# A change to a kernel

A Trainium2 kernel in Tile. Each change is traced through the code before it is run; then its result is given, and at the end why.

## The inputs

From the reference program:

~~~python
kernel_name = 'mk_conv_attn_hybrid_d4_conv_nhwc96_4543e3'
~~~

The reference program's inputs, by name, type and shape:

~~~text
x: float32 [4, 64, 64, 96]
L0_conv_in_proj_w: float32 [384, 96]
L0_conv_conv_w: float32 [192, 1, 3, 3]
L0_conv_conv_b: float32 [192]
L0_conv_x_proj_w: float32 [4, 38, 192]
L0_conv_dt_w: float32 [4, 192, 6]
L0_conv_dt_b: float32 [4, 192]
L0_conv_A_logs: float32 [768, 16]
L0_conv_Ds: float32 [768]
L0_conv_ln_w: float32 [192]
L0_conv_ln_b: float32 [192]
L0_conv_out_proj_w: float32 [96, 192]
L1_conv_in_proj_w: float32 [384, 96]
L1_conv_conv_w: float32 [192, 1, 3, 3]
L1_conv_conv_b: float32 [192]
L1_conv_x_proj_weight: float32 [4, 38, 192]
L1_conv_dt_projs_weight: float32 [4, 192, 6]
L1_conv_dt_projs_bias: float32 [4, 192]
L1_conv_A_logs: float32 [768, 16]
L1_conv_Ds: float32 [768]
L1_conv_ln_gamma: float32 [192]
L1_conv_ln_beta: float32 [192]
L1_conv_out_proj_w: float32 [96, 192]
L2_attn_Wqkv: float32 [96, 288]
L2_attn_bqkv: float32 [288]
L2_attn_Wff: float32 [96, 96]
L2_attn_bff: float32 [96]
L2_ffn_W1: float32 [384, 96]
L2_ffn_b1: float32 [384]
L2_ffn_W2: float32 [96, 384]
L2_ffn_b2: float32 [96]
L3_attn_Wqkv: float32 [96, 288]
L3_attn_bqkv: float32 [288]
L3_attn_Wff: float32 [96, 96]
L3_attn_bff: float32 [96]
L3_ffn_W1: float32 [384, 96]
L3_ffn_b1: float32 [384]
L3_ffn_W2: float32 [96, 384]
L3_ffn_b2: float32 [96]
~~~

## The kernel

This version passes the check below.

~~~python
from contextlib import ExitStack
import concourse.bass as bass
import concourse.tile as tile
from concourse import mybir
from concourse.masks import make_identity
from concourse._compat import with_exitstack
F32 = mybir.dt.float32
F16 = mybir.dt.float16
BF16 = mybir.dt.bfloat16
F8 = mybir.dt.float8e5
AF = mybir.ActivationFunctionType
ALU = mybir.AluOpType
C = 96
D = 192
N = 16
R = 6
K = 4
HW = 64
L = HW * HW
T = 512
NT = L // T
TB = 1024
NTB = L // TB
J = 3
NG = 2
GN = N // NG
POOL_N = ()
@with_exitstack
def kernel_body(ctx: ExitStack, tc: tile.TileContext, ins, out, layers=(0, 1, 2, 3)):
    nc = tc.nc
    NB = out.shape[0]
    wp = ctx.enter_context(tc.tile_pool(name="wp", bufs=1))
    big = ctx.enter_context(tc.tile_pool(name="big", bufs=1))
    sp = ctx.enter_context(tc.tile_pool(name="sp", bufs=1))
    ps = ctx.enter_context(tc.tile_pool(name="ps", bufs=1, space=bass.MemoryType.PSUM))
    dr = ctx.enter_context(tc.tile_pool(name="dr", bufs=1, space=bass.MemoryType.DRAM))
    def st(shape, dtype, tag, bufs, name=None):
        return sp.tile(shape, dtype, tag=tag, name=name or tag, bufs=bufs)
    def psB():
        return ps.tile([128, TB], F32, tag="psB", name="psB", bufs=2)
    def psY():
        return ps.tile([128, TB], F32, tag="psY", name="psY", bufs=1)
    def psM(shape):
        return ps.tile(shape, F32, tag="psM", name="psM", bufs=2)
    def rep(shape, name):
        return st(shape, F32, "rep", 10, name)
    def flow(shape, name, dtype=F32):
        return st(shape, dtype, "flow", 6, name)
    def raw(shape, name):
        return st(shape, F32, "raw", 2, name)
    def small(shape, name, dtype=F32):
        return st(shape, dtype, name, 2, name)
    ident = wp.tile([128, 128], F32, tag="ident", name="ident")
    make_identity(nc, ident)
    mhalf = wp.tile([128, 32], F32, tag="mhalf", name="mhalf")
    nc.vector.memset(mhalf, -0.5)
    gmat = wp.tile([C, C], F32, tag="gmat", name="gmat")
    nc.sync.dma_start(gmat, ins["c_gmat"])
    hmask = wp.tile([C, C], F32, tag="hmask", name="hmask")
    nc.sync.dma_start(hmask, ins["c_hmask"])
    m32 = small([128, 32], "m32")
    nc.vector.tensor_add(m32, ident[:, 0:32], ident[:, 32:64])
    nc.vector.tensor_add(m32, m32, ident[:, 64:96])
    nc.vector.tensor_add(m32, m32, ident[:, 96:128])
    sel = wp.tile([96, N, 128], BF16, tag="sel", name="sel")
    for i in range(2):
        nc.vector.tensor_copy(
            sel[:, :, 64 * i : 64 * i + 64],
            m32[0:96, N * i : N * i + N].unsqueeze(2).broadcast_to([96, N, 64]),
        )
    def load(name, shape, src, tag):
        t = wp.tile(shape, F32, tag=tag, name=tag)
        nc.sync.dma_start(t, src)
        return t
    def conv_weights(li):
        p = f"L{li}_"
        w = {}
        win = wp.tile([C, 2 * D], F32, tag="win", name="win")
        nc.sync.dma_start(win, ins[p + "win"])
        w["win"] = win
        w["wf"] = []
        for lo, hi in ((0, 5), (5, 9)):
            wf = rep([C, hi - lo, D], "wf")
            nc.sync.dma_start(wf, ins[p + "cw"][lo:hi].partition_broadcast(C))
            nc.vector.tensor_mul(wf, wf, win[:, 0:D].unsqueeze(1).broadcast_to([C, hi - lo, D]))
            w["wf"].extend(wf[:, tap, :] for tap in range(hi - lo))
        for name, cols in (("cb", 1), ("lnw", 1), ("lnb", 1), ("dtb", K), ("ds", K)):
            t = wp.tile([128, J, cols], F32, tag=name, name=name)
            for i in range(2):
                nc.sync.dma_start(t[64 * i : 64 * i + 64], ins[p + name].rearrange("(j c) k -> c j k", c=64))
            w[name] = t
        ow = wp.tile([128, J, C], F32, tag="ow", name="ow")
        a = wp.tile([128, K, J, N], F32, tag="a_", name="a_")
        for i in range(2):
            nc.sync.dma_start(ow[64 * i : 64 * i + 64], ins[p + "ow"].rearrange("(j c) o -> c j o", c=64))
            for k in range(K):
                nc.sync.dma_start(
                    a[64 * i : 64 * i + 64, k], ins[p + "alog"][k].rearrange("(j c) n -> c j n", c=64)
                )
        w["ow"] = ow
        nc.scalar.activation(a, a, AF.Exp)
        nc.vector.tensor_scalar_mul(a, a, -1.0)
        w["a"] = a
        xp = wp.tile([128, K, J, 76], F32, tag="xp", name="xp")
        nc.gpsimd.memset(xp, 0.0)
        dtw = wp.tile([76, K, J, 128], F32, tag="dtw", name="dtw")
        nc.gpsimd.memset(dtw[64:76], 0.0)
        for i in range(2):
            for j in range(J):
                src = ins[p + "xp"][64 * j : 64 * j + 64]
                rows = slice(64 * i, 64 * i + 64)
                nc.sync.dma_start(xp[rows, :, j, 16 * i : 16 * i + 16], src[:, :, R : R + N])
                nc.sync.dma_start(xp[rows, :, j, 32 + 16 * i : 48 + 16 * i], src[:, :, R + N :])
                nc.sync.dma_start(xp[rows, :, j, 64 + 6 * i : 70 + 6 * i], src[:, :, 0:R])
                nc.sync.dma_start(
                    dtw[64 + 6 * i : 70 + 6 * i, :, j, 64 * i : 64 * i + 64],
                    ins[p + "dtw"][:, :, 64 * j : 64 * j + 64],
                )
        w["xp"], w["dtw"] = xp, dtw
        dsum = wp.tile([128, J, 1], F32, tag="dsum", name="dsum")
        nc.vector.reduce_sum(dsum, w["ds"], axis=mybir.AxisListType.X)
        dg = wp.tile([128, J, 128], F32, tag="dg", name="dg")
        for j in range(J):
            nc.vector.tensor_scalar_mul(dg[:, j, :], ident, dsum[:, j, :])
        w["dg"] = dg
        return w
    def mlp_weights(li):
        p = f"L{li}_"
        w = {}
        for name, cols in (("qkv", 3 * C), ("ff", C)):
            t = wp.tile([C + 1, cols], F32, tag=p + name, name=p + name)
            nc.sync.dma_start(t[0:C], ins[p + "w" + name])
            nc.sync.dma_start(t[C : C + 1], ins[p + "b" + name])
            w[name] = t
        def quantized(name, src, shape):
            t = raw(shape, "wq")
            nc.sync.dma_start(t, src)
            q = wp.tile(shape, F8, tag=p + name, name=p + name)
            nc.vector.tensor_copy(q, t, saturate=False)
            return q
        w["w1"] = quantized("w1", ins[p + "w1"], [C, 4 * C])
        w["w2"] = quantized("w2", ins[p + "w2"].rearrange("(m p) c -> p m c", p=128), [128, 3, C])
        b1 = quantized("b1", ins[p + "b1"], [128, 3])
        b2 = quantized("b2", ins[p + "b2"].partition_broadcast(128), [128, C])
        for name, q in (("b1f", b1), ("b2f", b2)):
            t = wp.tile(q.shape, F32, tag=p + name, name=p + name)
            nc.vector.tensor_copy(t, q)
            w[name] = t
        return w
    W = {li: mlp_weights(li) for li in layers if li >= 2}
    def rsqrt(var, n, m, eps):
        t = small([n, m], "rs")
        nc.vector.tensor_scalar_add(t, var, eps)
        r = small([n, m], "rstd")
        nc.gpsimd.tensor_tensor(r, t, mhalf[0:n, 0:m], ALU.pow)
        return r
    def group_norm(x):
        stats = small([C, NT, 6], "gst")
        for t in range(NTB):
            xb = raw([C, TB], "xb")
            nc.sync.dma_start(xb, x[:, t * TB : (t + 1) * TB])
            for s in range(2):
                nc.vector.bn_stats(stats[:, 2 * t + s, :], xb[:, s * T : (s + 1) * T])
        mv = small([C, 2], "gmv")
        nc.vector.bn_aggr(mv, stats)
        pm = psM([C, 1])
        nc.tensor.matmul(pm, gmat, mv[:, 0:1], start=True, stop=True)
        mean = small([C, 1], "gmean")
        nc.vector.tensor_copy(mean, pm)
        dev = small([C, 1], "gdev")
        nc.vector.tensor_sub(dev, mv[:, 0:1], mean)
        nc.vector.tensor_mul(dev, dev, dev)
        nc.vector.tensor_add(dev, dev, mv[:, 1:2])
        pv = psM([C, 1])
        nc.tensor.matmul(pv, gmat, dev, start=True, stop=True)
        scale = rsqrt(pv, C, 1, 1e-5)
        shift = small([C, 1], "gshift")
        nc.vector.scalar_tensor_tensor(shift, mean, -1.0, scale, ALU.mult, ALU.mult)
        return scale, shift
    def conv_stage(w, xin, xc, zg):
        norms = [group_norm(x) for x in xin]
        rows = T // HW
        for t in range(NT):
            pads = []
            for i in range(2):
                r0, r1 = t * rows - 1, (t + 1) * rows + 1
                lo, hi = max(r0, 0), min(r1, HW)
                xb = rep([C, rows + 2, HW], "xr")
                nc.sync.dma_start(
                    xb[:, lo - r0 : hi - r0, :],
                    xin[i][:, lo * HW : hi * HW].rearrange("p (r c) -> p r c", c=HW),
                )
                pad = rep([C, rows + 2, HW + 2], "pad")
                nc.gpsimd.memset(pad[:, :, 0:1], 0.0)
                nc.gpsimd.memset(pad[:, :, HW + 1 : HW + 2], 0.0)
                if lo > r0:
                    nc.gpsimd.memset(pad[:, 0, 1 : HW + 1], 0.0)
                if hi < r1:
                    nc.gpsimd.memset(pad[:, rows + 1, 1 : HW + 1], 0.0)
                nc.vector.tensor_scalar(
                    pad[:, lo - r0 : hi - r0, 1 : HW + 1], xb[:, lo - r0 : hi - r0, :],
                    norms[i][0], norms[i][1], ALU.mult, ALU.add,
                )
                pads.append(pad)
            for j in range(J):
                p = psB()
                for tap in range(9):
                    for i in range(2):
                        nc.tensor.matmul(
                            p[64 * i : 64 * i + 64, 0:T], w["wf"][tap][:, 64 * j : 64 * j + 64],
                            pads[i][:, tap // 3 : tap // 3 + rows, tap % 3 : tap % 3 + HW],
                            start=(tap == 0), stop=(tap == 8),
                        )
                for i in range(2):
                    nc.tensor.matmul(
                        p[64 * i : 64 * i + 64, T:], w["win"][:, D + 64 * j : D + 64 * j + 64],
                        pads[i][:, 1 : 1 + rows, 1 : 1 + HW], start=True, stop=True,
                    )
                xo = flow([128, T], "xo")
                nc.scalar.activation(xo, p[:, 0:T], AF.Silu, bias=w["cb"][:, j, :])
                nc.sync.dma_start(xc[j][:, t * T : (t + 1) * T], xo)
                zo = flow([128, T], "zo")
                nc.scalar.activation(zo, p[:, T:], AF.Silu)
                nc.sync.dma_start(zg[j][:, t * T : (t + 1) * T], zo)
    def scan_stage(li, w, xc, y):
        def pieces(k, t):
            if li == 0:
                if k in (0, 2):
                    tt = t if k == 0 else NTB - 1 - t
                    img = lambda v: v[:, tt * TB : (tt + 1) * TB]
                    return img, [(lambda v: v if k == 0 else v[:, ::-1], lambda o: o)]
                cols = TB // HW
                tt = t if k == 1 else NTB - 1 - t
                img = lambda v: v.rearrange("p (h w) -> p h w", w=HW)[:, :, tt * cols : (tt + 1) * cols]
                def view(v):
                    v = v.rearrange("p h w -> p w h")
                    return v if k == 1 else v[:, ::-1, ::-1]
                return img, [(view, lambda o: o.rearrange("p (w h) -> p w h", h=HW))]
            img = lambda v: v[:, t * TB : (t + 1) * TB]
            if k == 0:
                return img, [(lambda v: v, lambda o: o)]
            s = 1 << k
            n = TB // (s * HW)
            def by_row(r):
                return (
                    lambda v: v.rearrange("p (a i b j) -> p i a b j", i=s, j=s, b=HW // s)[:, r],
                    lambda o: o.rearrange("p (a b i j) -> p i a b j", i=s, j=s, b=HW // s)[:, r],
                )
            def by_band(a):
                return (
                    lambda v: v.rearrange("p (a i b j) -> p a b i j", i=s, j=s, b=HW // s)[:, a],
                    lambda o: o.rearrange("p (a b i j) -> p a b i j", i=s, j=s, b=HW // s)[:, a],
                )
            return img, [by_row(r) for r in range(s)] if s < n else [by_band(a) for a in range(n)]
        def prepare(k, t):
            img, views = pieces(k, t)
            xs = []
            for j in range(J):
                xt = st([128, TB], F32, f"xs{j}", 1)
                if k == 0:
                    nc.sync.dma_start(xt, img(xc[j]))
                else:
                    r = raw([128, TB], "xraw")
                    rv = r
                    if li == 0 and k in (1, 3):
                        rv = r.rearrange("p (h w) -> p h w", h=HW)
                    nc.sync.dma_start(rv, img(xc[j]))
                    for src, dst in views:
                        nc.scalar.copy(dst(xt), src(rv))
                xs.append(xt)
            parts = [st([96, TB], BF16, f"sp{s}", 2) for s in "BC"]
            dts = raw([76, TB], "dts")
            for s in range(2):
                ss = slice(s * T, (s + 1) * T)
                pp = psM([76, T])
                for j in range(J):
                    nc.tensor.matmul(pp, w["xp"][:, k, j, :], xs[j][:, ss], start=(j == 0), stop=(j == J - 1))
                nc.scalar.copy(dts[64:76, ss], pp[64:76])
                cut = st([64, 3, T], BF16, "cut", 1)
                rest = raw([64, T], "rest")
                nc.scalar.copy(cut[:, 0, :], pp[0:64])
                nc.vector.tensor_sub(rest, pp[0:64], cut[:, 0, :])
                nc.scalar.copy(cut[:, 1, :], rest)
                nc.gpsimd.tensor_sub(cut[:, 2, :], rest, cut[:, 1, :])
                for q in range(3):
                    for v in range(2):
                        nc.sync.dma_start(parts[v][32 * q : 32 * q + 32, ss], cut[32 * v : 32 * v + 32, q, :])
            deltas = [st([128, TB], F32, f"delta{j}", 2) for j in range(J)]
            for j in range(J):
                for s in range(2):
                    ss = slice(s * T, (s + 1) * T)
                    pd = psM([128, T])
                    nc.tensor.matmul(pd, w["dtw"][64:76, k, j, :], dts[64:76, ss], start=True, stop=True)
                    steps = nc.scalar.activation(deltas[j][:, ss], pd, AF.Softplus, bias=w["dtb"][:, j, k : k + 1])
            dus = []
            for j in range(J):
                du = st([128, TB], F32, f"du{j}", 1)
                nc.gpsimd.tensor_mul(du, deltas[j], xs[j])
                dus.append(du)
            return xs, parts, deltas, dus, views, img
        blocks = [(k, t) for k in range(K) for t in range(NTB)]
        ready = prepare(*blocks[0])
        state = None
        for at, (k, t) in enumerate(blocks):
            (xs, parts, deltas, dus, views, img), ready = ready, None
            before, state = (None if t == 0 else state), None
            if t < NTB - 1:
                state = st([128, J * N], F32, "state", 2)
            for g in range(NG):
                states = range(g * GN, (g + 1) * GN)
                crep, brep = {}, {}
                for n in states:
                    for v, reps in ((1, crep), (0, brep)):
                        if v == 0 and n not in POOL_N:
                            continue
                        reps[n] = rep([128, TB], "crep" if v else "brep")
                        for s in range(2):
                            ss = slice(s * T, (s + 1) * T)
                            pc = psM([128, T])
                            nc.tensor.matmul(pc, sel[:, n, :], parts[v][:, ss], start=True, stop=True)
                            nc.scalar.copy(reps[n][:, ss], pc)
                for j in range(J):
                    py = psY()
                    if k == 0 and g == 0:
                        for s in range(2):
                            ss = slice(s * T, (s + 1) * T)
                            nc.tensor.matmul(py[:, ss], w["dg"][:, j, :], xs[j][:, ss], start=True, stop=False)
                    for n in states:
                        scale = w["a"][:, k, j, n : n + 1]
                        pb = psB()
                        if n in POOL_N:
                            a, bu = pb, flow([128, TB], "bu")
                            nc.scalar.activation(a, deltas[j], AF.Exp, scale=scale)
                            nc.gpsimd.tensor_mul(bu, dus[j], brep[n])
                        else:
                            a, bu = flow([128, TB], "a"), pb
                            nc.scalar.activation(a, deltas[j], AF.Exp, scale=scale)
                            for s in range(2):
                                ss = slice(s * T, (s + 1) * T)
                                nc.tensor.matmul(pb[:, ss], sel[:, n, :], parts[0][:, ss], start=True, stop=True)
                            nc.vector.tensor_mul(bu, pb, dus[j])
                        h = bu if n in POOL_N else a
                        c = j * N + n
                        nc.vector.tensor_tensor_scan(
                            h, a, bu, 0.0 if before is None else before[:, c : c + 1], ALU.mult, ALU.add
                        )
                        if state is not None:
                            nc.scalar.copy(state[:, c : c + 1], h[:, TB - 1 : TB])
                        nc.gpsimd.tensor_mul(h, h, crep[n])
                        for s in range(2):
                            ss = slice(s * T, (s + 1) * T)
                            nc.tensor.matmul(
                                py[:, ss], ident, h[:, ss],
                                start=(n == states[0] and not (k == 0 and g == 0)), stop=(n == states[-1]),
                            )
                    yb = img(y[j])
                    for src, dst in views:
                        yv = src(yb)
                        if k == 0 and g == 0:
                            nc.vector.tensor_copy(yv, dst(py))
                        else:
                            nc.vector.tensor_add(yv, dst(py), yv)
                if g == 0 and at + 1 < len(blocks):
                    ready = prepare(*blocks[at + 1])
    def tail_stage(w, y, zg, xin, xout):
        for t in range(NT):
            tt = slice(t * T, (t + 1) * T)
            pb = [psB(), psB()]
            pbs = [pb[0][:, 0:T], pb[0][:, T:], pb[1][:, 0:T]]
            for q in range(4):
                tok = slice(t * T + q * 128, t * T + (q + 1) * 128)
                pt = psM([128, 2, D])
                for j in range(J):
                    nc.tensor.transpose(pt[:, :, 64 * j : 64 * j + 64], y[j][:, tok], ident)
                mv = small([128, 2, 2], "ymv")
                for i in range(2):
                    ys = small([128, 6], "yst")
                    nc.vector.bn_stats(ys, pt[:, i, :])
                    nc.vector.bn_aggr(mv[:, i, :], ys)
                rstd = rsqrt(mv[:, :, 1], 128, 2, 1e-5)
                yn = raw([128, J, 2, 64], "yn")
                for i in range(2):
                    nc.vector.tensor_scalar(
                        yn[:, :, i, :], pt[:, i, :].rearrange("p (j c) -> p j c", c=64),
                        mv[:, i, 0:1], rstd[:, i : i + 1], ALU.subtract, ALU.mult,
                    )
                for j in range(J):
                    nc.tensor.transpose(
                        pbs[j][:, q * 128 : (q + 1) * 128], yn[:, j].rearrange("p i c -> p (i c)"), ident
                    )
            po = psY()
            for j in range(J):
                z = rep([128, T], "z")
                nc.sync.dma_start(z, zg[j][:, tt])
                gt = flow([128, T], "gt")
                nc.scalar.activation(gt, pbs[j], AF.Identity, bias=w["lnb"][:, j, :], scale=w["lnw"][:, j, :])
                nc.vector.tensor_mul(gt, gt, z)
                for i in range(2):
                    half = slice(64 * i, 64 * i + 64)
                    nc.tensor.matmul(
                        po[0:C, i * T : (i + 1) * T], w["ow"][half, j, :], gt[half], start=(j == 0), stop=(j == J - 1)
                    )
            for i in range(2):
                xb = rep([C, T], "xb")
                nc.sync.dma_start(xb, xin[i][:, tt])
                nc.vector.tensor_add(xb, po[0:C, i * T : (i + 1) * T], xb)
                nc.sync.dma_start(xout[i][:, tt], xb)
    def token_norm(xt):
        mv = small([128, 32, 2], "tmv")
        for q in range(32):
            ts = small([128, 6], "tst")
            nc.vector.bn_stats(ts, xt[:, q, :])
            nc.vector.bn_aggr(mv[:, q, :], ts)
        return mv, rsqrt(mv[:, :, 1], 128, 32, 1e-5)
    def normed_block(xt, t, mv, rstd):
        pn = psB()[0:C, 0:T]
        for q in range(4):
            a = 4 * t + q
            tn = raw([128, C], "tn")
            nc.vector.tensor_scalar(
                tn, xt[:, a, :], mv[:, a, 0:1], rstd[:, a : a + 1], ALU.subtract, ALU.mult
            )
            nc.tensor.transpose(pn[:, q * 128 : (q + 1) * 128], tn, ident)
        return pn
    def attention(li, xt):
        w = W[li]
        mv, rstd = token_norm(xt)
        tnT = big.tile([C + 1, L], F32, tag="y1", name="tnT")
        nc.gpsimd.memset(tnT[C : C + 1, :], 1.0)
        pkv = psY()[0:C, 0:C]
        for t in range(NT):
            pn = normed_block(xt, t, mv, rstd)
            nc.scalar.copy(tnT[0:C, t * T : (t + 1) * T], pn)
            for q in range(4):
                a = 4 * t + q
                pk = psM([128, 2 * C])
                nc.tensor.matmul(pk, tnT[:, a * 128 : (a + 1) * 128], w["qkv"][:, C:], start=True, stop=True)
                kv = flow([128, 2 * C], "kv")
                nc.scalar.copy(kv, pk)
                nc.tensor.matmul(pkv, kv[:, 0:C], kv[:, C:], start=(a == 0), stop=(a == 31))
        kvm = small([C, C], "kvm")
        nc.vector.tensor_mul(kvm, pkv, hmask)
        for t in range(NT):
            pq = psB()[0:C, 0:T]
            nc.tensor.matmul(pq, w["qkv"][:, 0:C], tnT[:, t * T : (t + 1) * T], start=True, stop=True)
            qT = flow([C, T], "qT")
            nc.scalar.copy(qT, pq)
            pv = psM([C, T])
            nc.tensor.matmul(pv, kvm, qT, start=True, stop=True)
            yT = flow([C + 1, T], "yT")
            nc.gpsimd.memset(yT[C : C + 1, :], 1.0)
            nc.scalar.copy(yT[0:C, :], pv)
            po = psM([128, 4, 128])
            for q in range(4):
                nc.tensor.matmul(po[:, q, 0:C], yT[:, q * 128 : (q + 1) * 128], w["ff"], start=True, stop=True)
            xb = xt[:, 4 * t : 4 * t + 4, :]
            nc.vector.tensor_add(xb, po[:, :, 0:C], xb)
    def feed_forward(li, xt):
        w = W[li]
        mv, rstd = token_norm(xt)
        for t in range(NT):
            pn = normed_block(xt, t, mv, rstd)
            tq = st([C, T], F8, "delta0", 2, "tq")
            nc.vector.tensor_copy(tq, pn, saturate=False)
            hq = st([128, 3, T], F8, "delta1", 2, "hq")
            for m in range(3):
                ph = psM([128, T])
                nc.tensor.matmul(ph, w["w1"][:, m * 128 : (m + 1) * 128], tq, start=True, stop=True)
                h16 = flow([128, T], "h16", F16)
                nc.scalar.copy(h16, ph)
                r16 = flow([128, T], "r16", F16)
                nc.vector.tensor_scalar(r16, h16, w["b1f"][:, m : m + 1], 0.0, ALU.add, ALU.max)
                nc.vector.tensor_copy(hq[:, m, :], r16, saturate=False)
            po = psY()[:, 0:T].rearrange("p (q c) -> p q c", c=128)
            for q in range(4):
                for m in range(3):
                    nc.tensor.matmul(
                        po[:, q, 0:C], hq[:, m, q * 128 : (q + 1) * 128], w["w2"][:, m, :],
                        start=(m == 0), stop=(m == 2),
                    )
            o16 = st([128, 4, C], F16, "xs0", 1, "o16")
            nc.scalar.copy(o16, po[:, :, 0:C])
            ob = st([128, 4, C], F16, "xs1", 1, "ob")
            nc.vector.tensor_add(ob, o16, w["b2f"].unsqueeze(1).broadcast_to([128, 4, C]))
            xb = xt[:, 4 * t : 4 * t + 4, :]
            nc.vector.tensor_add(xb, ob, xb)
    xcd = [dr.tile([128, L], F32, tag=f"xcd{j}", name=f"xcd{j}") for j in range(J)]
    zgd = [dr.tile([128, L], F32, tag=f"zgd{j}", name=f"zgd{j}") for j in range(J)]
    xd = {(li, b): dr.tile([C, L], F32, tag=f"xd{li}{b}", name=f"xd{li}{b}") for li in (0, 1) for b in range(NB)}
    for pair in range(NB // 2):
        xin = [ins["x"][2 * pair + i] for i in range(2)]
        for li in (0, 1):
            if li in layers:
                w = conv_weights(li)
                xout = [xd[li, 2 * pair + i] for i in range(2)]
                conv_stage(w, xin, xcd, zgd)
                y = [big.tile([128, L], F32, tag=f"y{j}", name=f"y{j}") for j in range(J)]
                scan_stage(li, w, xcd, y)
                tail_stage(w, y, zgd, xin, xout)
                xin = xout
        for i in range(2):
            b = 2 * pair + i
            xt = big.tile([128, 32, C], F32, tag="y0", name="xt")
            for t in range(NT):
                xb = rep([C, T], "xb")
                nc.sync.dma_start(xb, xin[i][:, t * T : (t + 1) * T])
                pt = psM([128, 4, 128])
                for q in range(4):
                    nc.tensor.transpose(pt[:, q, 0:C], xb[:, q * 128 : (q + 1) * 128], ident[0:C, 0:C])
                nc.scalar.copy(xt[:, 4 * t : 4 * t + 4, :], pt[:, :, 0:C])
            for li in (2, 3):
                if li in layers:
                    attention(li, xt)
                    feed_forward(li, xt)
            nc.sync.dma_start(out[b].rearrange("(a p) c -> p a c", p=128), xt)
def lay_out(inputs):
    import numpy as np
    a = {}
    x = np.asarray(inputs["x"])
    a["x"] = x.transpose(0, 3, 1, 2).reshape(x.shape[0], C, L)
    names = {
        0: ("x_proj_w", "dt_w", "dt_b", "ln_w", "ln_b"),
        1: ("x_proj_weight", "dt_projs_weight", "dt_projs_bias", "ln_gamma", "ln_beta"),
    }
    for li, (xp, dtw, dtb, lnw, lnb) in names.items():
        g = {k: np.asarray(inputs[f"L{li}_conv_{k}"]) for k in
             ("in_proj_w", "conv_w", "conv_b", xp, dtw, dtb, "A_logs", "Ds", lnw, lnb, "out_proj_w")}
        p = f"L{li}_"
        a[p + "win"] = g["in_proj_w"].T
        a[p + "cw"] = g["conv_w"].reshape(D, 9).T
        a[p + "cb"] = g["conv_b"].reshape(D, 1)
        a[p + "xp"] = g[xp].transpose(2, 0, 1)
        a[p + "dtw"] = g[dtw].transpose(2, 0, 1)
        a[p + "dtb"] = g[dtb].T
        a[p + "alog"] = g["A_logs"].reshape(K, D, N)
        a[p + "ds"] = g["Ds"].reshape(K, D).T
        a[p + "lnw"] = g[lnw].reshape(D, 1)
        a[p + "lnb"] = g[lnb].reshape(D, 1)
        a[p + "ow"] = g["out_proj_w"].T
    for li in (2, 3):
        p, q = f"L{li}_", f"L{li}_attn_"
        a[p + "wqkv"] = np.asarray(inputs[q + "Wqkv"])
        a[p + "bqkv"] = np.asarray(inputs[q + "bqkv"]).reshape(1, 3 * C)
        a[p + "wff"] = np.asarray(inputs[q + "Wff"])
        a[p + "bff"] = np.asarray(inputs[q + "bff"]).reshape(1, C)
        q = f"L{li}_ffn_"
        a[p + "w1"] = np.asarray(inputs[q + "W1"]).T
        a[p + "b1"] = np.asarray(inputs[q + "b1"]).reshape(3, 128).T
        a[p + "w2"] = np.asarray(inputs[q + "W2"]).T
        a[p + "b2"] = np.asarray(inputs[q + "b2"])
    a["c_gmat"] = np.kron(np.eye(C // 3), np.full((3, 3), 1.0 / 3.0)).astype(np.float32)
    a["c_hmask"] = np.kron(np.eye(C // 16), np.full((16, 16), 0.25)).astype(np.float32)
    return {k: np.ascontiguousarray(v) for k, v in a.items()}
def build(a, layers=(0, 1, 2, 3)):
    import concourse.bacc as bacc
    import numpy as np
    nc = bacc.Bacc("TRN2", target_bir_lowering=False, num_devices=1)
    arrays = {f"in_{k}": v for k, v in a.items()}
    aps = {
        k: nc.dram_tensor(f"in_{k}", v.shape, mybir.dt.from_np(v.dtype), kind="ExternalInput").ap()
        for k, v in a.items()
    }
    out = nc.dram_tensor("out_0", (a["x"].shape[0], L, C), F32, kind="ExternalOutput").ap()
    with tile.TileContext(nc) as tc:
        kernel_body(tc, aps, out, layers=layers)
    return nc, arrays
def kernel(**inputs):
    from concourse.bass_utils import run_bass_kernel_spmd as run
    a = lay_out(inputs)
    nc, arrays = build(a)
    r = run(nc, [arrays], core_ids=[0])
    return r.results[0]["out_0"].reshape(a["x"].shape[0], HW, HW, C)
~~~

## The check

Each version is built for the chip and then run in the instruction-level simulator with its race detector on. The run must end, and the outputs must be finite and agree with the reference within bounds. A version can fail by a data race, a semaphore race, a deadlock, NaN or inf, wrong values, a read of memory that it has not written, or a refusal by the build. The simulator fills memory that was never written with NaN and refuses most reads of bytes that still belong to an earlier tile. Tile gives a tile its slot at its first write; tiles of one tag take their slots in the order in which the code first writes them, while other ready work may be reordered; a deadlock over slots is found when the kernel is built.

## Change 1, to the kernel above

~~~diff
--- before.py
+++ after.py
@@ -1,4 +1,4 @@
-from contextlib import ExitStack
+from contextlib import ExitStack, nullcontext
 import concourse.bass as bass
 import concourse.tile as tile
 from concourse import mybir
@@ -24,7 +24,7 @@
 J = 3
 NG = 2
 GN = N // NG
-POOL_N = ()
+POOL_N = (1, 4, 7, 10, 13)
 @with_exitstack
 def kernel_body(ctx: ExitStack, tc: tile.TileContext, ins, out, layers=(0, 1, 2, 3)):
     nc = tc.nc
@@ -252,6 +252,9 @@
                     lambda o: o.rearrange("p (a b i j) -> p a b i j", i=s, j=s, b=HW // s)[:, a],
                 )
             return img, [by_row(r) for r in range(s)] if s < n else [by_band(a) for a in range(n)]
+        last = {"act": None}
+        def behind():
+            return nullcontext() if last["act"] is None else tc.issue_after(last["act"])
         def prepare(k, t):
             img, views = pieces(k, t)
             xs = []
@@ -291,7 +294,11 @@
                     ss = slice(s * T, (s + 1) * T)
                     pd = psM([128, T])
                     nc.tensor.matmul(pd, w["dtw"][64:76, k, j, :], dts[64:76, ss], start=True, stop=True)
-                    steps = nc.scalar.activation(deltas[j][:, ss], pd, AF.Softplus, bias=w["dtb"][:, j, k : k + 1])
+                    with behind():
+                        done = nc.scalar.activation(
+                            deltas[j][:, ss], pd, AF.Softplus, bias=w["dtb"][:, j, k : k + 1]
+                        )
+                    last["act"] = done.ins
             dus = []
             for j in range(J):
                 du = st([128, TB], F32, f"du{j}", 1)
@@ -328,13 +335,15 @@
                     for n in states:
                         scale = w["a"][:, k, j, n : n + 1]
                         pb = psB()
+                        a = pb if n in POOL_N else flow([128, TB], "a")
+                        with behind():
+                            done = nc.scalar.activation(a, deltas[j], AF.Exp, scale=scale)
+                        last["act"] = done.ins
                         if n in POOL_N:
-                            a, bu = pb, flow([128, TB], "bu")
-                            nc.scalar.activation(a, deltas[j], AF.Exp, scale=scale)
+                            bu = flow([128, TB], "bu")
                             nc.gpsimd.tensor_mul(bu, dus[j], brep[n])
                         else:
-                            a, bu = flow([128, TB], "a"), pb
-                            nc.scalar.activation(a, deltas[j], AF.Exp, scale=scale)
+                            bu = pb
                             for s in range(2):
                                 ss = slice(s * T, (s + 1) * T)
                                 nc.tensor.matmul(pb[:, ss], sel[:, n, :], parts[0][:, ss], start=True, stop=True)
~~~

### Trace

1. The diff, hunk by hunk.
   - Import: adds `nullcontext`.
   - `POOL_N = ()` becomes `(1, 4, 7, 10, 13)`. This enables the branches that allocate `brep` (tag "rep", 10 slots), take `bu` from tag "flow" (6 slots) and place `a` in a "psB" PSUM tile (2 slots).
   - `last` and `behind()` are new. They hold the latest ScalarE activation and open `tc.issue_after` on it.
   - The Softplus in `prepare` is wrapped and recorded. It writes the `delta{j}` halves from a "psM" tile.
   - The Exp in the scan is hoisted above the branch, wrapped and recorded. It writes `pb` for n in `POOL_N`, otherwise a "flow" tile.
   - The branch bodies keep only `bu`: a "flow" tile, or `pb`.

2. `nullcontext` is imported before use, and `last` is a dict defined in `scan_stage` ahead of `prepare`. The first Softplus sees `last["act"] is None` and opens the null context. Every later one chains to `done.ins`. Each edge points from an earlier traced activation to a later one on the same engine, so these edges alone form no cycle. No semaphore is touched by hand.

3. Operand legality for n = 1.
   - ScalarE Exp writes F32 into `pb`, a [128, 1024] PSUM tile of 4096 bytes, or two banks. ScalarE may write 4-byte types to PSUM.
   - `nc.gpsimd.tensor_mul(bu, dus[j], brep[n])` has a flow tile, a `du` tile and a rep tile. All three are in SBUF, so GpSimd never touches PSUM.
   - The scan reads `a` from PSUM and `bu` from SBUF and writes `h = bu` in SBUF. That is one PSUM tensor input, which the Trainium skill's PSUM page permits for VectorE; a second would read as zeros.
   - `before[:, c : c + 1]` is an SBUF scalar.
   - The last GpSimd multiply uses `h` and `crep[n]`, both in SBUF. This closes.

4. Do the new values have writers? `brep[n]` is written by two `nc.scalar.copy` halves, 0:512 and 512:1024, from matmuls with `parts[0]`. `parts[0]` is the "B" part, the same source that the non-pool branch uses for `pb`. `crep` uses `parts[1]`. In the pool branch, `a` is fully written by Exp before the scan, and `bu` is fully written by the multiply. In-place scanning with `h = bu` mirrors the existing in-place form with `h = a`: element i is read before it is written, on a single stream. The values stay sound.

5. Space: no pool's `bufs` changes and no tile exceeds existing sizes. `brep` is 4096 bytes per partition under a tag that already holds `crep` of 4096 bytes, and `bu` matches `a`. There is no growth.

6. How many "rep" tiles are alive at once? For g = 0, `states = range(0, 8)`, and the pool members are 1, 4 and 7. The allocation loop visits v = 1 and then v = 0 for each n:
   - slot uses 1 to 3: crep0, crep1, brep1
   - 4 to 7: crep2, crep3, crep4, brep4
   - 8 to 10: crep5, crep6, crep7
   - 11: brep7

   The tag is declared by `st(shape, F32, "rep", 10, name)`, so ten slots exist. With `POOL_N` empty the count was 8. For g = 1, the states 8 to 15 contain 10 and 13, giving 8 + 2 = 10, which fits exactly.

7. Can an earlier tile be released before brep7 is written? All the reps are filled before the `for j in range(J)` loop, and each is read in every j. crep0 is last read by `nc.gpsimd.tensor_mul(h, h, crep[n])` at j = 2, n = 0. crep1 and brep1 are last read at j = 2, n = 1, and the rest later still. In code order the earliest release is therefore that of crep0, after j = 2, n = 0. Conv-stage tiles of this tag (wf, xr, pad) have their last readers before the scan and can only leave all ten slots free. They add none.

8. Could reordering let j = 2, n = 0 run before brep7 exists? Its `a` is a "flow" tile, and flow tiles are first written in code order. Within j = 0 that order is a0, bu1, a2, a3, bu4, a5, a6, bu7, then a0 of j = 1, and later a0 of j = 2. The first write of bu7 at j = 0 is `nc.gpsimd.tensor_mul(bu, dus[j], brep[n])` with n = 7, which reads brep7. Every flow tile of j = 1 and j = 2 stands behind it, so the multiply that would release crep0 cannot have its `h`.

9. A second, independent chain gives the same result. `py = psY()` has one slot. The j = 0 tile is freed only after its `tensor_add` or `tensor_copy` into y. That needs the n = 7 accumulation matmul with `stop=True`, hence h7 and hence brep7. The accumulations of j = 1 and j = 2 stay behind it. Alone this chain would not stop the crep0 multiply, but step 8's flow order does.

10. The cycle is therefore: the write of brep7 needs a rep slot; the slot needs a last reader at j = 2, in code order first crep0's at n = 0; that reader needs the flow tile a0 of j = 2; that tile comes after bu7 of j = 0 in first-write order; and bu7 reads brep7. It arises in the first block, k = 0, t = 0, g = 0 of layer 0, with no dependence on timing.

11. The remaining places, briefly.
   - psB: two slots serve both branches, and each tile is released after its scan.
   - Flow: each n still uses one flow tile, because the pool branch moves `a` to PSUM.
   - Softplus chain: `prepare` for the next block is traced after the g = 0 loop, so its edges follow the last Exp of that group. `delta{j}` has two slots, one for the current block and one for the next, while `xs{j}` and `du{j}` have one. `xs` is read by the scan only in g = 0, but `du` is still needed in g = 1, so the next `du` waits for that. No Exp of g = 1 reads the next `du`, so no extra cycle forms there.

12. Weighing: operands, values, space and the new ordering edges hold. The slot count of 11 against 10 in tag "rep" is certain on every schedule and is met while slots are assigned at build time, before any simulated access. The forecast is a slot deadlock found by the build.

Verdict before the run: it deadlocks (chance of passing: 3 in 100).

### Result

The version deadlocked.

~~~text
DeadlockException: Deadlock detected!
Tile xp_13558 (needed by I-13559, InstMemset from kernel.py::105) is waiting for a slot of tag 'xp' (without tag= or offset=, a tile's tag is its name) of pool 'wp' (bufs=1); all of that tag's slots are held by xp_190.
Tile dtw_13560 (needed by I-13561, InstMemset from kernel.py::107) is waiting for a slot of tag 'dtw' (without tag= or offset=, a tile's tag is its name) of pool 'wp' (bufs=1); all of that tag's slots are held by dtw_192.
Tile lnw_13532 (needed by I-13533, InstDMACopy from kernel.py::90) is waiting for a slot of tag 'lnw' (without tag= or offset=, a tile's tag is its name) of pool 'wp' (bufs=1); all of that tag's slots are held by lnw_164.
Tile lnb_13535 (needed by I-13536, InstDMACopy from kernel.py::90) is waiting for a slot of tag 'lnb' (without tag= or offset=, a tile's tag is its name) of pool 'wp' (bufs=1); all of that tag's slots are held by lnb_167.
Tile dtb_13538 (needed by I-13539, InstDMACopy from kernel.py::90) is waiting for a slot of tag 'dtb' (without tag= or offset=, a tile's tag is its name) of pool 'wp' (bufs=1); all of that tag's slots are held by dtb_170.
Tile dg_13588 (needed by I-13589, InstTensorScalarPtr from kernel.py::124) is waiting for a slot of tag 'dg' (without tag= or offset=, a tile's tag is its name) of pool 'wp' (bufs=1); all of that tag's slots are held by dg_220.
Tile ow_13544 (needed by I-13546, InstDMACopy from kernel.py::95) is waiting for a slot of tag 'ow' (without tag= or offset=, a tile's tag is its name) of pool 'wp' (bufs=1); all of that tag's slots are held by ow_176.
Tile a__13545 (needed by I-13547, InstDMACopy from kernel.py::97) is waiting for a slot of tag 'a_' (without tag= or offset=, a tile's tag is its name) of pool 'wp' (bufs=1); all of that tag's slots are held by a__177.
[cut]
~~~

## Trying a fix

Steps 6 to 10 found this fault. Printed lines, such as xp_13558 behind xp_190, show later conv weights waiting on weights the stuck scan still holds; the "rep" line is likely in the cut part. Repair: build each brep at its use, so eight creps leave two rotating slots.

~~~diff
--- before.py
+++ after.py
@@ -316,15 +316,13 @@
             for g in range(NG):
                 states = range(g * GN, (g + 1) * GN)
-                crep, brep = {}, {}
-                for n in states:
-                    for v, reps in ((1, crep), (0, brep)):
-                        if v == 0 and n not in POOL_N:
-                            continue
-                        reps[n] = rep([128, TB], "crep" if v else "brep")
-                        for s in range(2):
-                            ss = slice(s * T, (s + 1) * T)
-                            pc = psM([128, T])
-                            nc.tensor.matmul(pc, sel[:, n, :], parts[v][:, ss], start=True, stop=True)
-                            nc.scalar.copy(reps[n][:, ss], pc)
+                def spread(n, v):
+                    r = rep([128, TB], "crep" if v else "brep")
+                    for s in range(2):
+                        ss = slice(s * T, (s + 1) * T)
+                        pc = psM([128, T])
+                        nc.tensor.matmul(pc, sel[:, n, :], parts[v][:, ss], start=True, stop=True)
+                        nc.scalar.copy(r[:, ss], pc)
+                    return r
+                crep = {n: spread(n, 1) for n in states}
                 for j in range(J):
                     py = psY()
@@ -342,5 +340,5 @@
                         if n in POOL_N:
                             bu = flow([128, TB], "bu")
-                            nc.gpsimd.tensor_mul(bu, dus[j], brep[n])
+                            nc.gpsimd.tensor_mul(bu, dus[j], spread(n, 0))
                         else:
                             bu = pb
~~~

Each group holds eight creps, and each brep has one reader, the GpSimd multiply written right after it, so two slots suffice and every holder's last reader precedes the next claim. All five pool states remain and no bytes are added; an eleventh 4096-byte slot would probably overflow SBUF. Remaining risks are extra psM turns, the activation chain, and the scan of `a` from PSUM. In code order none of these closes a cycle. Chance of passing: 87 in 100.

The patched version passed the check.

The run confirms that 11 tiles no longer compete for 10 slots; the patched version was not run on a chip. It cures the fault for the check and keeps all five pooled states, but gives up sharing one `brep` over three j: each is rebuilt per j, and a third waits for an earlier multiply. "weights the stuck scan still holds" is false for `lnw`, `lnb` and `ow`: `tail_stage` reads them. The SBUF overflow stays untested.

## Why change 1 failed

The deciding rule is that tiles of one tag are first written in code order, so a tile beyond the slot count can be placed only if some holder's last reader does not depend on it. The rule comes from the check's statement of slot assignment, and the count from the code. Before the change, the empty `POOL_N` protected these lines: 8 "rep" tiles per group against 10 slots.

On a chip. The build stops while the instructions are being ordered, so no program exists and nothing reaches a chip.

The trace in hindsight. The forecast was right, and by the real cause. Steps 6, 7, 8 and 10 decided it and hold.

Step 9 is false where it says "A second, independent chain gives the same result": the single `psY` slot does not by itself block the `crep[0]` multiply at j = 2, as the same step later admits. It needs the "flow" limit too.

The build result confirms a slot deadlock, though the printed lines name "wp" tags and not "rep". The trace did not foresee those secondary waits. It named no second fault, and the patched version showed none. No step rested on left-out lines.

To carry over. When a change makes a branch take extra tiles of a shared tag, count them per group in allocation order against `bufs`, and check whether the first tile to be released has its last reader behind a use of the tile that does not fit. Count every group, since here group 1 fits exactly and group 0 does not.
